# A change to a kernel

A Trainium2 kernel in raw Bass. Each change is traced through the code before it is run; then its result is given, and at the end why.

## The inputs

From the reference program:

~~~python
kernel_name = 'mk_macaron_d1_jaxref_r8_17dc33'
~~~

The reference program's inputs, by name, type and shape:

~~~text
L0_attn_x: float32 [8, 512, 128]
L0_attn_W_attn: float32 [384, 128]
L0_attn_W_proj: float32 [128, 128]
L0_attn_lora_attn_A: float32 [128, 64]
L0_attn_lora_attn_B: float32 [64, 384]
L0_attn_lora_proj_A: float32 [128, 64]
L0_attn_lora_proj_B: float32 [64, 128]
L0_attn_bn_gamma: float32 [384]
L0_attn_bn_beta: float32 [384]
L0_ffn_gate_w: float32 [32, 128]
L0_ffn_gate_up_w: float32 [32, 128, 128]
L0_ffn_down_w: float32 [32, 128, 64]
~~~

## The kernel

This version passes the check below. Parts that the changes do not touch are left out, as marked.

~~~python
from contextlib import ExitStack
import numpy as np
import concourse.bass as bass
from concourse import mybir
F32 = mybir.dt.float32
F32R = mybir.dt.float32r
ALU = mybir.AluOpType
ACT = mybir.ActivationFunctionType
AX_X = mybir.AxisListType.X
P = 128
TILES = 4
CHUNK = TILES * P
CHUNKS = 8
EXPERTS = 32
# ... lines 15 to 18 left out
MASKED = -1e30
# ... lines 20 to 28 left out
        self.ahead, self.main = ahead, main
def after(eng, sem, value):
    if not isinstance(value, int) or value > 0:
        eng.wait_ge(sem, value)
def hold(eng, sem, value):
    if isinstance(value, int):
        after(eng, sem, value)
    else:
        eng.wait_ge(sem, value)
        eng.nop(nofuse=True)
def rows(x_sb, c):
    return x_sb[:, TILES * c:TILES * c + TILES, :] if isinstance(c, int) else x_sb[:, bass.ds(TILES * c, TILES), :]
def setup_phase(ctx, nc, d, w, x_sb, bank, qkv):
    def sem(name):
        return ctx.enter_context(nc.semaphore(name))
# ... lines 44 to 66 left out
    const_step = sem("const_step")
# ... lines 68 to 70 left out
    steps = {"gate": -1, "gu0": -1, "gu1": 0, "dn0": 1, "gu2": 2, "lora": 3, "gu3": 4, "dn1": 5, "gu4": 6,
# ... lines 72 to 75 left out
    def sync(sp):
# ... lines 77 to 83 left out
        sp.dma_start(x_sb[:, 0:TILES, :], d["x"][0].rearrange("(n p) h -> p n h", p=P)).then_inc(x_in[0], 16)
        gu(0)
        gu(1)
        sp.dma_start(x_sb[:, TILES:2 * TILES, :], d["x"][1].rearrange("(n p) h -> p n h", p=P)).then_inc(x_in[1], 16)
# ... lines 88 to 99 left out
    def loads(act):
        act.dma_start(gate_nat, d["gate"]).then_inc(gate_in, 16)
        for dst, src in ((attn_nat, d["W_attn"].rearrange("(m p) c -> p m c", p=P)), (proj_nat, d["W_proj"]),
# ... lines 103 to 105 left out
            act.dma_start(dst, src).then_inc(small_in, 16)
# ... lines 107 to 111 left out
    def scalar(act, name):
        act.wait_ge(turned, number[name])
        if name[:2] == "gu":
            for t, hi, lo in halves(int(name[2])):
                i = act.activation(hi, t, ACT.Copy)
        elif name[:2] == "dn":
            q = int(name[2])
            i = act.activation(w["d_hi"][:, 4 * q:4 * q + 4, :].rearrange("p a b -> p (a b)"), b, ACT.Copy)
        elif name == "gate":
            i = act.activation(w["r_hi"][:], b[:, 0:EXPERTS], ACT.Copy)
        elif name == "lora":
            act.activation(la_at, b[0:EDIM, 0:P], ACT.Copy)
            i = act.activation(lp_at, b[0:EDIM, P:2 * P], ACT.Copy)
        elif name == "attn":
            act.activation(w["gamma_beta"][:], b[:, 3 * P:3 * P + 6], ACT.Copy)
            i = act.activation(w["qkv_t"][:], b[:, 0:3 * P], ACT.Copy)
        elif name == "delta":
            i = act.activation(delta, b[:, 0:3 * P], ACT.Copy)
        elif name == "projm":
            i = act.activation(projm_t, b[:, 0:P], ACT.Copy)
        elif name == "comb":
            i = act.activation(w["out_t"][:], b[:, 0:P], ACT.Copy)
        i.then_inc(copied, 1)
    def vector(dve, name):
        dve.wait_ge(copied, number[name])
        if name[:2] == "gu":
            for t, hi, lo in halves(int(name[2])):
                i = dve.tensor_tensor(lo, t, hi.bitcast(F32), ALU.subtract)
        elif name[:2] == "dn":
            q = int(name[2])
            s = slice(4 * q, 4 * q + 4)
            i = dve.tensor_tensor(w["d_lo"][:, s, :].rearrange("p a b -> p (a b)"), b,
                                  w["d_hi"][:, s, :].bitcast(F32).rearrange("p a b -> p (a b)"), ALU.subtract)
        elif name == "gate":
            i = dve.tensor_tensor(w["r_lo"][:], b[:, 0:EXPERTS], w["r_hi"][:].bitcast(F32), ALU.subtract)
        elif name == "delta":
            qkv_t = w["qkv_t"][:].rearrange("c (r j) -> c r j", j=3)
            i = dve.tensor_tensor(qkv_t, delta.rearrange("c (j r) -> c r j", j=3), qkv_t, ALU.add)
        else:
            i = dve.memset(w["nothing"][:], 0.0)
        i.then_inc(passed, 1)
    def gpsimd(pool):
        pool.memset(w["ident"][:], 0.0).then_inc(const_step, 1)
        pool.wait_ge(const_step, 1)
        pool.affine_select(out=w["ident"][:], in_=w["ident"][:], compare_op=ALU.not_equal, fill=1.0, base=0,
# ... lines 157 to 167 stand in the diff
        ident = w["ident"]
        if name == "gate":
            pe.wait_ge(const_step, 2)
            pe.wait_ge(gate_in, 16)
        after(pe, passed, number[name] - 1)
        if name[:2] == "gu":
            q = int(name[2])
            pe.wait_ge(gu_in[q], 16)
            for j in range(4):
                i = pe.transpose(b[:, j * P:j * P + P], gu_nat[:, 4 * q + j, :], ident[:])
        elif name[:2] == "dn":
            q = int(name[2])
            pe.wait_ge(dn_in[q], 16)
            for e in range(4):
                n = 4 * q + e
                i = pe.transpose(b[:, e * P:e * P + P], dn_nat[:, n * P:n * P + P], ident[:])
        elif name == "gate":
            i = pe.transpose(b[:, 0:EXPERTS], gate_nat, ident[0:EXPERTS, 0:EXPERTS])
        elif name == "lora":
            pe.wait_ge(small_in, 16 * 8)
            pe.transpose(b[0:EDIM, 0:P], la_a, ident[:])
            i = pe.transpose(b[0:EDIM, P:2 * P], lp_a, ident[:])
        elif name == "attn":
            for m in range(3):
                pe.transpose(b[:, m * P:m * P + P], attn_nat[:, m, :], ident[:])
            i = pe.transpose(b[:, 3 * P:3 * P + 6], bn_nat, ident[0:6, 0:6])
        elif name == "delta":
            for j in range(3):
                i = pe.matmul(b[:, j * P:j * P + P], la_b[:, j * P:j * P + P], la_at, start=True, stop=True)
        elif name == "projm":
            pe.matmul(b[:, 0:P], proj_nat, ident[:], start=True, stop=False)
            i = pe.matmul(b[:, 0:P], lp_b, lp_at, start=False, stop=True)
        elif name == "comb":
            i = pe.matmul(b[:, 0:P], proj_nat, projm_t, start=True, stop=True)
        i.then_inc(turned, 1)
    setup = Phase(tensor, scalar, vector, gpsimd, sync)
    setup.steps, setup.loads, setup.x_in, setup.const_step = steps, loads, x_in, const_step
    return setup
def ffn_buffers(ctx, nc):
    def sb(name, shape, dt=F32):
        return ctx.enter_context(nc.sbuf_tensor(name, shape, dt))
# ... lines 209 to 214 stand in the diff
    return dict(
        ln_f=ln_set("lnf"), ln_q=ln_set("lnq"),
        x_t=sb("x_t", [P, 2, 2, CHUNK], F32R),
        comb_t=sb("comb_t", [EXPERTS, CHUNK]),
        share=sb("share", [P, 2, GROUP, CHUNK]),
        scaled=sb("scaled", [P, 2, CHUNK]), hid=sb("hid", [P, 2, CHUNK]),
# ... lines 221 to 231 stand in the diff
    hid_hi, hid_lo, y_sb, top, wsum, winv = buf["hid_hi"], buf["hid_lo"], buf["y_sb"], buf["top"], buf["wsum"], buf["winv"]
    logits, rest, z, chosen, th = buf["logits"], buf["rest"], buf["z"], buf["chosen"], buf["th"]
    den, den_inv, num, wt, wn = buf["den"], buf["den_inv"], buf["num"], buf["wt"], buf["wn"]
    if qkv:
        x2_t, v_t = qkv["x2_t"], qkv["v_t"]
# ... lines 237 to 247 left out
    y_made = sem("y_made")
    misc_ready = sem("misc_ready")
    misc_read = sem("misc_read")
# ... lines 251 to 263 left out
    proj_stats_made = sem("proj_stats_made")
    stored = sem("stored")
    GATE_BANK, UP_BANK, Y_BANK, MISC_BANK = 0, 2, 4, 7
# ... lines 267 to 275 stand in the diff
        if not isinstance(c, int):
            return True
        return c >= 1 if step[2] == PREV else c <= CHUNKS - 2
    def before(c):
        if isinstance(c, int) and c < 1:
            return 0 if c < 0 else N_NEXT
        if isinstance(c, int) and c == CHUNKS:
            return before(c - 1) + N_PREV
        return 2 * N_NEXT + (c - 1) * (N_NEXT + N_PREV)
    def count(name, c):
        return before(c) + ([s[0] for s in STEPS if there(s, c)].index(name) + 1)
    def on_chunks(eng, slot):
        for p in range(PAIRS):
            slot(0, 0, p)
        with eng.Fori(0, (CHUNKS - 2) // UNROLL) as k:
# ... lines 291 to 293 left out
        for p in range(PAIRS):
            slot(CHUNKS - 1, (CHUNKS - 1) % 2, p)
    def steps_at(c, p, late):
# ... lines 297 to 305 stand in the diff
        return isinstance(c, int) and c == 0
    def tensor(pe):
        ident = w["ident"]
        def three(dst, hi, lo, x_hi, x_lo, start, stop):
            pe.matmul(dst, hi, x_hi, start=start, stop=False)
            pe.matmul(dst, hi, x_lo, start=False, stop=False)
            return pe.matmul(dst, lo, x_hi, start=False, stop=stop)
        def down(c, p):
            g = PAIRS * c + p
            if p == 0:
                after(pe, y_made, c)
            after(pe, hi_made, g + 1)
            after(pe, lo_made, g + 1)
            b = p % HSPLIT
            three(y_bank, w["d_hi"][:, p, :], w["d_lo"][:, p, :], hid_hi[:, b, :], hid_lo[:, b, :],
# ... lines 321 to 328 stand in the diff
                    last = pe.transpose(misc[:, i * P:i * P + P], y_sb[:, i * P:i * P + P], ident[:])
            elif name in ("turn_x", "turn_n"):
                ln, k = (ln_f, c + 2) if name == "turn_x" else (ln_q, c)
                after(pe, ln["xn_made"], k)
                for i in range(TILES):
                    last = pe.transpose(misc[:, i * P:i * P + P], ln["xn"][:, i, :], ident[:])
            elif name == "route":
                for i in range(TILES):
                    s = slice(i * P, i * P + P)
                    o = misc[:, i * EXPERTS:(i + 1) * EXPERTS]
                    pe.matmul(o, x_t[:, nxt, 0, s], w["r_hi"][:], start=True, stop=False)
                    pe.matmul(o, x_t[:, nxt, 1, s], w["r_hi"][:], start=False, stop=False)
# ... lines 341 to 347 stand in the diff
                    last = pe.transpose(misc[0:EXPERTS, i * P:i * P + P], wn[:, i, :], ident[:])
            elif name == "turn_v":
                for i in range(TILES):
                    last = pe.transpose(misc[:, i * P:i * P + P], v_t[:, i * P:i * P + P], ident[:])
            last.then_inc(misc_ready, 1)
        def slot(c, par, p):
# ... lines 354 to 356 left out
            if p == 0:
                after(pe, misc_read, before(c))
            after(pe, scaled_made, g - 1)
            three(bank[:, UP_BANK + b, :], w["u_hi"][:, p, :], w["u_lo"][:, p, :],
                  x_hi, x_lo, True, True).then_inc(up_ready, 1)
            after(pe, hid_made, g - 1)
            three(bank[:, GATE_BANK + b, :], w["g_hi"][:, p, :], w["g_lo"][:, p, :],
# ... lines 364 to 372 left out
        def ahead(*names):
            for name in names:
                if name in SETUP:
                    setup.tensor(pe, name)
                else:
                    step(name, -1, 1)
# ... lines 379 to 384 left out
        return Parts(ahead, main)
    def scalar(act):
        def copy_y(c):
            after(act, down_done, PAIRS * c)
            if isinstance(c, int) and c == CHUNKS:
                act.wait_ge(misc_ready, count("add", c - 1))
            act.activation(y_sb[:], y_bank, ACT.Copy).then_inc(y_made, 1)
        def read(name, c, par):
            n = count(name, c)
            nxt = 1 - par
            if name == "turn_x":
                after(act, misc_ready, n)
                act.activation(x_t[:, nxt, 0, :], misc, ACT.Copy).then_inc(misc_half, 1)
            elif name == "turn_w":
                after(act, misc_ready, n)
                after(act, comb_stored, 16 * (c + 1))
                act.activation(comb_t[:], misc[0:EXPERTS, :], ACT.Copy).then_inc(misc_read, 1)
            elif name == "turn_n":
                after(act, misc_ready, n)
# ... lines 404 to 414 stand in the diff
                               ACT.Copy).then_inc(misc_read, 1)
        def split_hi(g, p):
# ... lines 417 to 422 stand in the diff
        def slot(c, par, p):
            g = PAIRS * c + p
            for name in setup_at(c, p - 1):
                setup.scalar(act, name)
            for name in steps_at(c, p, 1):
# ... lines 428 to 435 stand in the diff
            if not (is_first(c) and p == 0):
                split_hi(g - 1, (p - 1) % PAIRS)
        def ahead(*names):
# ... lines 439 to 444 stand in the diff
                    read(name, -1, 1)
        def main():
# ... lines 447 to 452 stand in the diff
    def vector(dve):
        def ln_stats(ln, chunk, k, also=None):
            if also is not None:
                hold(dve, misc_read, also)
            elif setup and isinstance(chunk, int) and chunk < 2:
                dve.wait_ge(setup.x_in[chunk], 16)
            x = rows(x_sb, chunk)
            for i in range(TILES):
                last = dve.bn_stats(ln["stats"][:, i, :], x[:, i, :])
            last.then_inc(ln["stats_made"], 1)
            hold(dve, ln["stats_made"], k + 1)
# ... lines 464 to 476 stand in the diff
                for i in range(TILES):
                    last = dve.match_replace(rest[:, i, :], top[:, i, :], logits[:, i, :], MASKED)
                last.then_inc(rest_made, 1)
# ... lines 480 to 482 left out
            after(dve, misc_ready, count("route", c))
            dve.tensor_copy(logits[:].rearrange("p a b -> p (a b)"),
                            misc[:, 0:TILES * EXPERTS]).then_inc(misc_read, 1)
            hold(dve, misc_read, count("route", c))
            for i in range(TILES):
                last = dve.max(top[:, i, :], logits[:, i, :])
            last.then_inc(top_made, 1)
            after(dve, top_made, k + 1)
            dve.tensor_tensor(z[:], logits[:], top[:, :, 0:1].to_broadcast([P, TILES, EXPERTS]),
                              ALU.subtract).then_inc(z_made, 1)
        def weigh(c, part):
            k = c + 1
            if part == 0:
                after(dve, th_made, k + 1)
                dve.tensor_scalar(den[:], th[:], -1.0, 1.0, ALU.mult, ALU.add).then_inc(den_made, 1)
                after(dve, chosen_made, k + 1)
                dve.scalar_tensor_tensor(out=num[:], in0=th[:], scalar=1.0, in1=chosen[:],
# ... lines 500 to 512 stand in the diff
                dve.scalar_tensor_tensor(out=wn[:], in0=wt[:], scalar=0.5,
                                         in1=winv[:].to_broadcast([P, TILES, EXPERTS]),
                                         op0=ALU.mult, op1=ALU.mult).then_inc(wn_made, 1)
        def read(name, c, par):
            n = count(name, c)
            nxt = 1 - par
            if name == "add":
                x = rows(x_sb, c - 1)
                after(dve, misc_ready, n)
                dve.tensor_tensor(x, misc.rearrange("p (a b) -> p a b", a=TILES), x,
                                  ALU.add).then_inc(misc_read, 1)
            elif name == "turn_x":
                after(dve, misc_half, c + 2)
                dve.tensor_tensor(x_t[:, nxt, 1, :], misc, x_t[:, nxt, 0, :].bitcast(F32),
                                  ALU.subtract).then_inc(misc_read, 1)
            elif name == "route":
                pick(c, 0)
            elif name in ("q", "k", "v"):
                m = "qkv".index(name)
# ... lines 532 to 538 stand in the diff
            for name in setup_at(c, p - 1):
                setup.vector(dve, name)
            for name in steps_at(c, p, 1):
                read(name, c, par)
            follows = not isinstance(c, int) or c < CHUNKS - 1
            if follows and p == 0:
# ... lines 545 to 561 stand in the diff
            after(dve, up_ready, g + 1)
            after(dve, hid_made, g - 1)
            dve.tensor_tensor(scaled[:, b, :], bank[:, UP_BANK + b, :],
                              share[:, p // GROUP % 2, p % GROUP, :], ALU.mult).then_inc(scaled_made, 1)
            after(dve, scaled_made, g + 1)
            after(dve, silu_made, g + 1)
            after(dve, lo_made, g - 1)
            dve.tensor_tensor(hid[:, b, :], bank[:, GATE_BANK + b, :], scaled[:, b, :],
                              ALU.mult).then_inc(hid_made, 1)
# ... lines 571 to 581 stand in the diff
                    pick(-1, 1)
                elif name in SETUP:
                    setup.vector(dve, name)
                else:
                    read(name, -1, 1)
        def main():
            on_chunks(dve, slot)
# ... lines 589 to 595 stand in the diff
    def gpsimd(pool):
        def rstd(ln, k):
            after(pool, ln["mv_made"], k + 1)
# ... lines 599 to 610 stand in the diff
                               hid_hi[:, p % HSPLIT, :].bitcast(F32), ALU.subtract).then_inc(lo_made, 1)
        def ahead():
            rstd(ln_f, 0)
        def main():
            on_chunks(pool, slot)
            if qkv:
                rstd(ln_q, CHUNKS - 1)
        return Parts(ahead, main)
    def sync(sp):
        def send_comb(k, par):
            hold(sp, misc_read, count("turn_w", k - 1))
            sp.dma_start(comb_d[par], comb_t[:]).then_inc(comb_stored, 16)
        def spread(c, par, q):
            if q == 0:
                hold(sp, comb_stored, 16 * (c + 1))
            hold(sp, scaled_made, PAIRS * c + GROUP * (q - 1))
# ... lines 627 to 630 left out
        def store(c):
            hold(sp, misc_read, count("add", c))
            dst = out[c - 1] if isinstance(c, int) else out[bass.ds(c - 1, 1)].rearrange("a t h -> (a t) h")
            sp.dma_start(dst.rearrange("(n p) h -> p n h", p=P), rows(x_sb, c - 1)).then_inc(stored, 16)
        def chunk(c, par):
# ... lines 636 to 657 left out
    phase.misc_read, phase.steps, phase.proj_stats_made = misc_read, before(CHUNKS) + N_PREV, proj_stats_made
    return phase
def attention_phase(ctx, nc, w, x_sb, bank, buf, qkv, before_it):
    def sb(name, shape, dt=F32):
        return ctx.enter_context(nc.sbuf_tensor(name, shape, dt))
    def sem(name):
        return ctx.enter_context(nc.semaphore(name))
# ... lines 665 to 673 left out
    out_v = sb("out_v", [P, P])
    shift_row = sb("shift_row", [P, P])
    q_n, k_n, y_sb = qkv["x2_t"], qkv["v_t"], buf["y_sb"]
# ... lines 677 to 686 left out
    shift_made = sem("shift_made")
# ... lines 688 to 697 left out
    y_ready = sem("y_ready")
    y_made = sem("y_made")
# ... lines 700 to 715 stand in the diff
        return not isinstance(b, int) or b + 1 < CHUNKS
    def has_last(b):
# ... lines 718 to 726 stand in the diff
        def turn(b, j):
            if j == 0:
                after(pe, exp_made, TILES * b + TILES)
            after(pe, (even_made, odd_made)[j % 2], 2 * b + j // 2)
            for i in range(j, TILES):
                last = pe.transpose(bank[:, T_BANK + j % 2, i * P:i * P + P], probs[:, i, j * P:j * P + P],
                                    w["ident"][:])
            last.then_inc(t_ready, 1)
        def scores(b, i):
# ... lines 736 to 740 left out
            if i:
                pe.matmul(bank[:, i, 0:i * P], q_n[:, i * P:n], k_n[:, 0:i * P], start=True, stop=True)
            pe.matmul(bank[:, i, i * P:n], q_n[:, i * P:n], k_n[:, i * P:n], start=True, stop=False)
            pe.matmul(bank[:, i, i * P:n], w["ident_b"][:], w["causal_b"][:], start=False,
                      stop=True).then_inc(s_ready, 1)
        def part(b):
            if runs(b):
                turn(b, 0)
# ... lines 749 to 757 stand in the diff
                scores(b + 1, 0)
                scores(b + 1, 1)
            if runs(b):
                turn(b, 2)
                turn(b, 3)
# ... lines 763 to 780 stand in the diff
        def exps(b, i):
            after(act, low_made, TILES * b + i + 1)
# ... lines 783 to 785 left out
            act.activation(probs[:, i, 0:n], bank[:, i, 0:n], ACT.Exp, scale=-1.0, bias=low[:, i:i + 1],
                           accum_out=psum_row[:, i:i + 1]).then_inc(exp_made, 1)
        def odd(b, j):
            after(act, t_ready, TILES * b + j + 1)
            after(act, y_ready, b)
            act.activation(probs_t[:, j, j * P:CHUNK], bank[:, T_BANK + 1, j * P:CHUNK],
                           ACT.Copy).then_inc(odd_made, 1)
        def part(b):
            if scored(b):
                hold(act, s_ready, TILES * (b + 1))
                act.activation(q_n[:], flat(qkv["q"], b + 1), ACT.Identity, scale=q_scale[:],
                               bias=q_shift[:]).then_inc(q_made, 1)
            if runs(b):
                odd(b, 1)
            if scored(b):
                exps(b + 1, 0)
                exps(b + 1, 1)
            if runs(b):
                odd(b, 3)
            if scored(b):
                exps(b + 1, 2)
                exps(b + 1, 3)
            if runs(b):
# ... lines 809 to 817 stand in the diff
        last.then_inc(bn_step, 1)
        dve.wait_ge(bn_rstd_made, 1)
        col = lambda t: t[:].rearrange("p (a b) -> p a b", b=1)
        dve.tensor_tensor(col(bn_scale), w["gamma_beta"][:, 0:3].rearrange("p (a b) -> p a b", b=1), bn_rstd[:], ALU.mult).then_inc(bn_step, 1)
        dve.wait_ge(bn_step, 2)
        dve.tensor_tensor(col(bn_mean), bn_mv[:, :, 0:1], col(bn_scale), ALU.mult).then_inc(bn_step, 1)
        dve.wait_ge(bn_step, 3)
        dve.tensor_tensor(bn_shift[:], w["gamma_beta"][:, 3:6], bn_mean[:], ALU.subtract).then_inc(bn_step, 1)
        dve.wait_ge(bn_step, 4)
        dve.tensor_scalar(q_scale[:], bn_scale[:, 0:1], -SCALE, None, ALU.mult).then_inc(bn_step, 1)
        dve.tensor_scalar(q_shift[:], bn_shift[:, 0:1], -SCALE, None, ALU.mult).then_inc(bn_step, 1)
        dve.tensor_scalar(out_v[:], w["out_t"][:], bn_scale[:, 2:3], None, ALU.mult).then_inc(bn_step, 1)
# ... lines 830 to 832 left out
        def even(b, j):
            after(dve, t_ready, TILES * b + j + 1)
            after(dve, y_ready, b)
            dve.tensor_copy(probs_t[:, j, j * P:CHUNK], bank[:, T_BANK, j * P:CHUNK]).then_inc(even_made, 1)
        def lows(b, i):
            after(dve, s_ready, TILES * b + i + 1)
            after(dve, exp_made, TILES * (b - 1) + i + 1)
            dve.tensor_reduce(low[:, i:i + 1], bank[:, i, 0:i * P + P], AX_X, ALU.min).then_inc(low_made, 1)
        def part(b):
            if scored(b):
                after(dve, s_ready, TILES * (b + 1))
                dve.tensor_scalar(k_n[:], flat(qkv["k"], b + 1), bn_scale[:, 1:2], bn_shift[:, 1:2],
                                  ALU.mult, ALU.add).then_inc(k_made, 1)
            if runs(b):
                even(b, 0)
            if has_last(b):
                dve.wait_ge(shift_added, 1)
                hold(dve, o_ready, b)
# ... lines 851 to 857 stand in the diff
            if runs(b):
                after(dve, exp_made, TILES * b + TILES)
                after(dve, x_done, b)
                dve.reciprocal(inv_row[:], psum_row[:]).then_inc(inv_made, 1)
            if scored(b):
                lows(b + 1, 0)
                lows(b + 1, 1)
            if runs(b):
                even(b, 2)
            if scored(b):
# ... lines 868 to 875 stand in the diff
        pool.wait_ge(bn_ve_made, 1)
        pool.tensor_tensor(bn_rstd[:], bn_ve[:], w["neg_half"][:, 0:3, :], ALU.pow).then_inc(bn_rstd_made, 1)
        def copy_v(b):
            hold(pool, y_ready, b)
            pool.tensor_copy(v_n[:], rows(qkv["v"], b)).then_inc(v_made, 1)
        pool.wait_ge(before_it.misc_read, before_it.steps)
        copy_v(0)
        pool.wait_ge(shift_made, 1)
        pool.tensor_tensor(x_sb[:], x_sb[:], shift_row[:].rearrange("p (a b) -> p a b", a=1)
                           .to_broadcast([P, TILES * CHUNKS, P]), ALU.add).then_inc(shift_added, 1)
        with pool.Fori(1, CHUNKS) as b:
            copy_v(b)
    phase = Phase(tensor, scalar, vector, gpsimd, None)
    phase.x_done = x_done
    return phase
def build(nc, x, W_attn, W_proj, lora_attn_A, lora_attn_B, lora_proj_A, lora_proj_B, gamma, beta, gate, gate_up,
          down, out):
    d = {"x": x, "W_attn": W_attn, "W_proj": W_proj, "lora_attn_A": lora_attn_A, "lora_attn_B": lora_attn_B,
         "lora_proj_A": lora_proj_A, "lora_proj_B": lora_proj_B, "gamma": gamma, "beta": beta, "gate": gate,
         "gate_up": gate_up, "down": down}
    with ExitStack() as ctx:
        def sb(name, shape, dt=F32):
            return ctx.enter_context(nc.sbuf_tensor(name, shape, dt))
        bank = ctx.enter_context(nc.psum_tensor("bank", [P, 8, CHUNK], F32))
        x_sb = sb("x_sb", [P, CHUNKS * TILES, P])
        w = {n: sb(n, [P, PAIRS, P], F32R) for n in ("g_hi", "g_lo", "u_hi", "u_lo", "d_hi", "d_lo")}
        w |= {n: sb(n, [P, EXPERTS], F32R) for n in ("r_hi", "r_lo")}
        w |= {"qkv_t": sb("qkv_t", [P, 3 * P]), "nothing": sb("nothing", [P, 1]), "out_t": sb("out_t", [P, P]), "ident": sb("ident", [P, P]),
# ... lines 904 to 910 stand in the diff
        buf = ffn_buffers(ctx, nc)
# ... lines 912 to 919 stand in the diff
            ffn_a.sync(sp).main()
            ffn_c.sync(sp).main()
        @block.gpsimd
        def _(pool):
            setup.gpsimd(pool)
            a, c = ffn_a.gpsimd(pool), ffn_c.gpsimd(pool)
            a.ahead()
            a.main()
            attn.gpsimd(pool)
            c.ahead()
            c.main()
        @block.scalar
# ... lines 932 to 965 stand in the diff
        "L0_ffn_gate_w", "L0_ffn_gate_up_w", "L0_ffn_down_w"]
def kernel(**inputs):
# ... lines 968 to 980 left out
~~~

## The check

Each version is built for the chip and then run in the instruction-level simulator with its race detector on. The run must end, and the outputs must be finite and agree with the reference within bounds. A version can fail by a data race, a semaphore race, a deadlock, NaN or inf, wrong values, a read of memory that it has not written, or a refusal by the build. The simulator fills memory that was never written with NaN and refuses most reads of bytes that still belong to an earlier tile. The race detector takes semaphore waits and drains, with what follows from them, as order. Queue order serves between TensorE's matmuls and transposes, except in the row-tile case below; on another engine it does not order a compute instruction's write after an earlier compute instruction's read, whatever the distance. It also counts as data races, when nothing orders them, two engines on one PSUM bank and 32-partition quadrant, reads included; two matmuls from different row tiles of one tiling mode into one bank and quadrant; and two Pool instructions in which different Q7 cores both read or both write the same 16 partitions, the cores being counted from each operand's start partition. A wait on an engine's compute instruction covers its earlier compute instructions. Most reads of SBUF or PSUM bytes last written under another tensor's name are refused, padding included.

## Change 1, to the kernel above

~~~diff
--- before.py
+++ after.py
@@ -157,11 +157,12 @@
                            pattern=[[-1, P]], channel_multiplier=1).then_inc(const_step, 1)
         pool.memset(w["neg_half"][:], -0.5).then_inc(const_step, 1)
         pool.memset(w["eps"][:], EPS).then_inc(const_step, 1)
+        pool.memset(w["zero"][:], 0.0).then_inc(const_step, 1)
         pool.memset(causal, 0.0).then_inc(const_step, 1)
-        pool.wait_ge(const_step, 5)
+        pool.wait_ge(const_step, 6)
         pool.affine_select(out=causal, in_=causal, compare_op=ALU.is_ge, fill=-MASKED, base=0,
                            pattern=[[-1, P]], channel_multiplier=1).then_inc(const_step, 1)
-        pool.wait_ge(const_step, 6)
+        pool.wait_ge(const_step, 7)
         pool.tensor_copy(w["causal_b"][:], causal).then_inc(const_step, 1)
         pool.tensor_copy(w["ident_b"][:], w["ident"][:]).then_inc(const_step, 1)
     def tensor(pe, name):
@@ -209,6 +210,7 @@
     def ln_set(name):
         return {"stats": sb(f"{name}_stats", [P, TILES, 6]), "mv": sb(f"{name}_mv", [P, TILES, 2]),
                 "ve": sb(f"{name}_ve", [P, TILES, 1]), "rstd": sb(f"{name}_rstd", [P, TILES, 1]),
+                "shift": sb(f"{name}_shift", [P, TILES, 1]),
                 "xn": sb(f"{name}_xn", [P, TILES, P])}
     small = {n: sb(n, [P, TILES, EXPERTS]) for n in
              ("logits", "rest", "z", "chosen", "th", "den", "den_inv", "num", "wt", "wn")}
@@ -221,11 +223,12 @@
         hid_hi=sb("hid_hi", [P, HSPLIT, CHUNK], F32R), hid_lo=sb("hid_lo", [P, HSPLIT, CHUNK], F32R),
         y_sb=sb("y_sb", [P, CHUNK]), top=sb("top", [P, TILES, TOPK]),
         wsum=sb("wsum", [P, TILES, 1]), winv=sb("winv", [P, TILES, 1]), **small)
-def ffn_phase(ctx, nc, tag, w, x_sb, bank, buf, qkv=None, setup=None, out=None):
+def ffn_phase(ctx, nc, tag, w, x_sb, bank, buf, qkv=None, setup=None, final=None, out=None):
     def sem(name):
         return ctx.enter_context(nc.semaphore(f"{name}_{tag}"))
     def ln_sems(name):
-        return {n: sem(f"{name}_{n}") for n in ("stats_made", "mv_made", "ve_made", "rstd_made", "xn_made")}
+        return {n: sem(f"{name}_{n}") for n in ("stats_made", "mv_made", "ve_made", "rstd_made",
+                                                "prod_made", "shift_made", "xn_made")}
     ln_f = buf["ln_f"] | ln_sems("lnf")
     ln_q = buf["ln_q"] | ln_sems("lnq") if qkv else None
     x_t, comb_t, share, scaled, hid = buf["x_t"], buf["comb_t"], buf["share"], buf["scaled"], buf["hid"]
@@ -267,9 +270,10 @@
     y_bank = bank[:, Y_BANK, :]
     misc = bank[:, MISC_BANK, :]
     NEXT, PREV = 1, -1
-    STEPS = [("turn_x", 3, NEXT), ("route", 4, NEXT), ("add", 5, PREV), ("turn_w", 9, NEXT)]
-    STEPS += [("turn_n", 10, PREV), ("q", 11, PREV), ("k", 12, PREV), ("v", 13, PREV),
+    STEPS = [("turn_x", 3, NEXT), ("route", 4, NEXT), ("add", 5, PREV), ("turn_w", 10, NEXT)]
+    STEPS += [("turn_n", 11, PREV), ("q", 12, PREV), ("k", 12, PREV), ("v", 13, PREV),
               ("turn_v", 14, PREV)] if qkv else []
+    PROJ_BANK = {"q": MISC_BANK, "k": 6, "v": 5}
     N_NEXT = sum(s[2] == NEXT for s in STEPS)
     N_PREV = len(STEPS) - N_NEXT
     def there(step, c):
@@ -297,9 +301,6 @@
         return [s[0] for s in STEPS if s[1] == p - late and there(s, c)]
     SETUP = setup.steps if setup else {}
     last_steps = [s[0] for s in STEPS if s[2] == PREV]
-    OWN = {"q": GATE_BANK, "k": GATE_BANK + 1, "v": UP_BANK}
-    def proj_bank(name, c):
-        return bank[:, OWN[name], :] if isinstance(c, int) and c == CHUNKS else misc
     def setup_at(c, p):
         return [n for n, at in SETUP.items() if at == p >= 0] if is_first(c) else []
     def is_first(c):
@@ -321,8 +322,7 @@
                   p == 0, p == PAIRS - 1).then_inc(down_done, 1)
         def step(name, c, par):
             nxt = 1 - par
-            own = isinstance(c, int) and c == CHUNKS and name in OWN
-            after(pe, misc_read, count("turn_n", c) if own else count(name, c) - 1)
+            after(pe, misc_read, count("turn_n", c) if name in ("k", "v") else count(name, c) - 1)
             if name == "add":
                 after(pe, y_made, c)
                 for i in range(TILES):
@@ -341,7 +341,8 @@
                     last = pe.matmul(o, x_t[:, nxt, 0, s], w["r_lo"][:], start=False, stop=True)
             elif name in "qkv":
                 m = "qkv".index(name)
-                last = pe.matmul(bank[:, OWN[name], :] if own else misc, w["qkv_t"][:, m * P:m * P + P], x2_t[:], start=True, stop=True)
+                last = pe.matmul(bank[:, PROJ_BANK[name], :], w["qkv_t"][:, m * P:m * P + P], x2_t[:],
+                                 start=True, stop=True)
             elif name == "turn_w":
                 after(pe, wn_made, c + 2)
                 for i in range(TILES):
@@ -404,11 +405,11 @@
                 act.activation(x2_t[:], misc, ACT.Copy).then_inc(misc_read, 1)
             elif name in ("q", "k"):
                 hold(act, proj_stats_made, 3 * (c - 1) + "qkv".index(name) + 1)
-                act.activation(rows(qkv[name], c - 1).rearrange("p a b -> p (a b)"), proj_bank(name, c),
+                act.activation(rows(qkv[name], c - 1).rearrange("p a b -> p (a b)"), bank[:, PROJ_BANK[name], :],
                                ACT.Copy).then_inc(misc_read, 1)
             elif name == "v":
                 after(act, proj_stats_made, 3 * (c - 1) + 3)
-                act.activation(v_t[:], proj_bank(name, c), ACT.Copy).then_inc(misc_read, 1)
+                act.activation(v_t[:], bank[:, PROJ_BANK[name], :], ACT.Copy).then_inc(misc_read, 1)
             elif name == "turn_v":
                 hold(act, misc_ready, n)
                 act.activation(rows(qkv["v"], c - 1).rearrange("p a b -> p (a b)"), misc,
@@ -417,6 +418,13 @@
             after(act, hid_made, g + 1)
             after(act, down_done, g + 1 - HSPLIT)
             act.activation(hid_hi[:, p % HSPLIT, :], hid[:, p % 2, :], ACT.Copy).then_inc(hi_made, 1)
+        def ln_apply(ln, chunk, k):
+            hold(act, ln["shift_made"], k + 1)
+            x = rows(x_sb, chunk)
+            for i in range(TILES):
+                last = act.activation(ln["xn"][:, i, :], x[:, i, :], ACT.Identity, scale=ln["rstd"][:, i, :],
+                                      bias=ln["shift"][:, i, :])
+            last.then_inc(ln["xn_made"], 1)
         def tanh_z(k):
             after(act, z_made, k + 1)
             act.activation(th[:], z[:], ACT.Tanh, scale=0.5).then_inc(th_made, 1)
@@ -428,8 +436,13 @@
                 read(name, c, par)
             if p == LAG and not is_first(c):
                 copy_y(c)
-            if p == 6 and (not isinstance(c, int) or c < CHUNKS - 1):
+            follows = not isinstance(c, int) or c < CHUNKS - 1
+            if follows and p == 2:
+                ln_apply(ln_f, c + 1, c + 1)
+            if follows and p == 6:
                 tanh_z(c + 1)
+            if qkv and not is_first(c) and p == 10:
+                ln_apply(ln_q, c - 1, c - 1)
             after(act, gate_ready, g + 1)
             gate_bank = bank[:, GATE_BANK + p % 2, :]
             act.activation(gate_bank, gate_bank, ACT.Silu).then_inc(silu_made, 1)
@@ -439,6 +452,8 @@
             for name in names:
                 if name == "tanh":
                     tanh_z(0)
+                elif name == "apply":
+                    ln_apply(ln_f, 0, 0)
                 elif name in SETUP:
                     setup.scalar(act, name)
                 else:
@@ -447,6 +462,8 @@
             on_chunks(act, slot)
             split_hi(PAIRS * CHUNKS - 1, PAIRS - 1)
             copy_y(CHUNKS)
+            if qkv:
+                ln_apply(ln_q, CHUNKS - 1, CHUNKS - 1)
             for name in last_steps:
                 read(name, CHUNKS, CHUNKS % 2)
         return Parts(ahead, main)
@@ -464,13 +481,6 @@
             for i in range(TILES):
                 last = dve.bn_aggr(ln["mv"][:, i, :], ln["stats"][:, i, :])
             last.then_inc(ln["mv_made"], 1)
-        def ln_apply(ln, chunk, k):
-            hold(dve, ln["rstd_made"], k + 1)
-            x = rows(x_sb, chunk)
-            for i in range(TILES):
-                last = dve.tensor_scalar(ln["xn"][:, i, :], x[:, i, :], ln["mv"][:, i, 0:1],
-                                         ln["rstd"][:, i, :], ALU.subtract, ALU.mult)
-            last.then_inc(ln["xn_made"], 1)
         def pick(c, part):
             k = c + 1
             if part == 1:
@@ -500,13 +510,12 @@
                                          op0=ALU.add, op1=ALU.mult).then_inc(num_made, 1)
                 after(dve, den_made, k + 1)
                 dve.reciprocal(den_inv[:], den[:]).then_inc(den_inv_made, 1)
-            elif part == 1:
+            else:
                 after(dve, num_made, k + 1)
                 after(dve, den_inv_made, k + 1)
                 dve.tensor_tensor(wt[:], num[:], den_inv[:], ALU.mult).then_inc(wt_made, 1)
                 after(dve, wt_made, k + 1)
                 dve.tensor_reduce(wsum[:], wt[:], AX_X, ALU.add).then_inc(wsum_made, 1)
-            else:
                 after(dve, wsum_made, k + 1)
                 dve.reciprocal(winv[:], wsum[:]).then_inc(winv_made, 1)
                 after(dve, winv_made, k + 1)
@@ -532,7 +541,7 @@
                 hold(dve, misc_ready, n)
                 at = c - 1 + CHUNKS * m
                 dst = w["proj_stats"][:, at, :] if isinstance(at, int) else w["proj_stats"][:, bass.ds(at, 1), :]
-                dve.bn_stats(dst, proj_bank(name, c)).then_inc(proj_stats_made, 1)
+                dve.bn_stats(dst, bank[:, PROJ_BANK[name], :]).then_inc(proj_stats_made, 1)
         def slot(c, par, p):
             g = PAIRS * c + p
             b = p % 2
@@ -545,17 +554,13 @@
                 ln_stats(ln_f, c + 1, c + 1)
             if setup and is_first(c) and p == PAIRS - 1:
                 dve.wait_ge(setup.x_in[2], 16)
-            if follows and p == 2:
-                ln_apply(ln_f, c + 1, c + 1)
             if follows and p == 6:
                 pick(c, 1)
-            if follows and p in (7, 8, 9):
-                weigh(c, p - 7)
+            if follows and p in (8, 9):
+                weigh(c, p - 8)
             if qkv and not is_first(c):
-                if p == 6:
+                if p == 7:
                     ln_stats(ln_q, c - 1, c - 1, count("add", c))
-                if p == 8:
-                    ln_apply(ln_q, c - 1, c - 1)
             if p % GROUP == 0:
                 q = p // GROUP
                 after(dve, share_in[q % 2], 32 * (2 * c + q // 2 + 1))
@@ -571,11 +576,11 @@
         def ahead(*names):
             for name in names:
                 if name == "stats":
+                    if final is not None:
+                        dve.wait_ge(final, 1)
                     ln_stats(ln_f, 0, 0)
-                elif name == "apply":
-                    ln_apply(ln_f, 0, 0)
                 elif name == "weigh":
-                    for part in range(3):
+                    for part in range(2):
                         weigh(-1, part)
                 elif name == "route":
                     pick(-1, 0)
@@ -589,7 +594,6 @@
             read("add", CHUNKS, 0)
             if qkv:
                 ln_stats(ln_q, CHUNKS - 1, CHUNKS - 1, count("add", CHUNKS))
-                ln_apply(ln_q, CHUNKS - 1, CHUNKS - 1)
                 for name in ("q", "k", "v"):
                     read(name, CHUNKS, 0)
         return Parts(ahead, main)
@@ -599,12 +603,16 @@
             pool.tensor_tensor(ln["ve"][:], ln["mv"][:, :, 1:2], w["eps"][:], ALU.add).then_inc(ln["ve_made"], 1)
             after(pool, ln["ve_made"], k + 1)
             pool.tensor_tensor(ln["rstd"][:], ln["ve"][:], w["neg_half"][:], ALU.pow).then_inc(ln["rstd_made"], 1)
+            after(pool, ln["rstd_made"], k + 1)
+            pool.tensor_tensor(ln["ve"][:], ln["mv"][:, :, 0:1], ln["rstd"][:], ALU.mult).then_inc(ln["prod_made"], 1)
+            after(pool, ln["prod_made"], k + 1)
+            pool.tensor_tensor(ln["shift"][:], w["zero"][:], ln["ve"][:], ALU.subtract).then_inc(ln["shift_made"], 1)
         def slot(c, par, p):
             g = PAIRS * c + p
             follows = not isinstance(c, int) or c < CHUNKS - 1
             if follows and p == 0:
                 rstd(ln_f, c + 1)
-            if qkv and not is_first(c) and p == 6:
+            if qkv and not is_first(c) and p == 7:
                 rstd(ln_q, c - 1)
             after(pool, hi_made, g + 1)
             pool.tensor_tensor(hid_lo[:, p % HSPLIT, :], hid[:, p % 2, :],
@@ -700,16 +708,21 @@
     o_ready = sem("o_ready")
     inv_made = sem("inv_made")
     x_done = sem("x_done")
-    T_BANK, Y_BANK, O_BANK = 4, 6, 7
-    y_bank = bank[:, Y_BANK, :]
-    o_bank = bank[:, O_BANK, :]
+    T_BANK, Y_BANK = 4, 6
+    y_bank = o_bank = bank[:, Y_BANK, :]
     SCALE = float(P) ** -0.5
-    def on_rows(eng, part):
+    def on_rows(eng, part, ahead):
         for b in (-1, 0, 1):
             part(b)
-        with eng.Fori(2, CHUNKS - 1) as b:
+        ahead("row 0 final")
+        with eng.Fori(2, CHUNKS - 2) as b:
             part(b)
+        ahead("part 5 done")
+        part(CHUNKS - 2)
+        ahead("part 6 done")
         part(CHUNKS - 1)
+        ahead("part 7 done")
+        part(CHUNKS)
     def runs(b):
         return not isinstance(b, int) or 0 <= b < CHUNKS
     def scored(b):
@@ -718,9 +731,7 @@
         return not isinstance(b, int) or b >= 1
     def flat(t, b):
         return rows(t, b).rearrange("p a b -> p (a b)")
-    def out_bank(b):
-        return bank[:, 0, :] if isinstance(b, int) and b == CHUNKS else o_bank
-    def tensor(pe):
+    def tensor(pe, ahead):
         pe.wait_ge(before_it.misc_read, before_it.steps)
         pe.wait_ge(bn_step, 9)
         pe.matmul(o_bank[:, 0:P], v_shift[:], w["out_t"][:], start=True, stop=True).then_inc(shift_ready, 1)
@@ -749,9 +760,8 @@
                 turn(b, 1)
             if has_last(b):
                 after(pe, y_made, b)
-                after(pe, x_done, b - 1)
                 for i in range(TILES):
-                    last = pe.matmul(out_bank(b)[:, i * P:i * P + P], y_sb[:, i * P:i * P + P], out_v[:],
+                    last = pe.matmul(o_bank[:, i * P:i * P + P], y_sb[:, i * P:i * P + P], out_v[:],
                                      start=True, stop=True)
                 last.then_inc(o_ready, 1)
             if scored(b):
@@ -763,18 +773,19 @@
             if scored(b):
                 scores(b + 1, 2)
                 scores(b + 1, 3)
+            if isinstance(b, int) and b == CHUNKS - 2:
+                ahead("in part 6")
             if runs(b):
                 after(pe, v_made, b + 1)
-                after(pe, y_made, b)
+                after(pe, x_done, b)
                 for j in range(TILES):
                     after(pe, (even_made, odd_made)[j % 2], 2 * b + j // 2 + 1)
                     last = pe.matmul(y_bank[:, j * P:CHUNK], v_n[:, j, :], probs_t[:, j, j * P:CHUNK],
                                      start=(j == 0), stop=True, skip_group_check=(j > 0))
                 last.then_inc(y_ready, 1)
         pe.wait_ge(shift_made, 1)
-        on_rows(pe, part)
-        return part
-    def scalar(act):
+        on_rows(pe, part, ahead)
+    def scalar(act, ahead):
         act.wait_ge(shift_ready, 1)
         act.activation(shift_row[:], o_bank[:, 0:P], ACT.Copy).then_inc(shift_made, 1)
         act.wait_ge(bn_step, 9)
@@ -809,9 +820,8 @@
                 after(act, y_ready, b + 1)
                 after(act, o_ready, b)
                 act.activation(y_sb[:], y_bank, ACT.Copy).then_inc(y_made, 1)
-        on_rows(act, part)
-        return part
-    def vector(dve):
+        on_rows(act, part, ahead)
+    def vector(dve, ahead):
         dve.wait_ge(before_it.proj_stats_made, 3 * CHUNKS)
         for m in range(3):
             last = dve.bn_aggr(bn_mv[:, m, :], w["proj_stats"][:, m * CHUNKS:(m + 1) * CHUNKS, :])
@@ -851,7 +861,7 @@
                 hold(dve, inv_made, b)
                 x = rows(x_sb, b - 1)
                 for i in range(TILES):
-                    last = dve.scalar_tensor_tensor(out=x[:, i, :], in0=out_bank(b)[:, i * P:i * P + P],
+                    last = dve.scalar_tensor_tensor(out=x[:, i, :], in0=o_bank[:, i * P:i * P + P],
                                                     scalar=inv_row[:, i:i + 1], in1=x[:, i, :],
                                                     op0=ALU.mult, op1=ALU.add)
                 last.then_inc(x_done, 1)
@@ -868,8 +878,7 @@
                 lows(b + 1, 2)
                 lows(b + 1, 3)
         dve.wait_ge(before_it.misc_read, before_it.steps)
-        on_rows(dve, part)
-        return part
+        on_rows(dve, part, ahead)
     def gpsimd(pool):
         pool.wait_ge(bn_step, 1)
         pool.tensor_tensor(bn_ve[:], bn_mv[:, :, 1:2], w["eps"][:, 0:3, :], ALU.add).then_inc(bn_ve_made, 1)
@@ -904,7 +913,7 @@
               "ident_b": sb("ident_b", [P, P], mybir.dt.bfloat16),
               "causal_b": sb("causal_b", [P, P], mybir.dt.bfloat16),
               "gamma_beta": sb("gamma_beta", [P, 6]),
-              "eps": sb("eps", [P, TILES, 1]), "neg_half": sb("neg_half", [P, TILES, 1]),
+              "eps": sb("eps", [P, TILES, 1]), "zero": sb("zero", [P, TILES, 1]), "neg_half": sb("neg_half", [P, TILES, 1]),
               "proj_stats": sb("proj_stats", [P, 3 * CHUNKS, 6])}
         qkv = {n: sb(f"{n}_all", [P, CHUNKS * TILES, P]) for n in "qkv"}
         qkv |= {"x2_t": sb("x2_t", [P, CHUNK]), "v_t": sb("v_t", [P, CHUNK])}
@@ -912,8 +921,10 @@
         setup = setup_phase(ctx, nc, d, w, x_sb, bank, qkv)
         ffn_a = ffn_phase(ctx, nc, "a", w, x_sb, bank, buf, qkv=qkv, setup=setup)
         attn = attention_phase(ctx, nc, w, x_sb, bank, buf, qkv, ffn_a)
-        ffn_c = ffn_phase(ctx, nc, "c", w, x_sb, bank, buf, out=out)
+        ffn_c = ffn_phase(ctx, nc, "c", w, x_sb, bank, buf, final=attn.x_done, out=out)
         block = ctx.enter_context(nc.Block())
+        def between(parts, steps):
+            return lambda place: parts.ahead(*steps.get(place, ()))
         @block.sync
         def _(sp):
             setup.sync(sp)
@@ -932,34 +943,27 @@
         def _(act):
             a, c = ffn_a.scalar(act), ffn_c.scalar(act)
             setup.loads(act)
-            a.ahead("gate", "turn_x", "gu0", "tanh", "turn_w")
+            a.ahead("apply", "gate", "turn_x", "gu0", "tanh", "turn_w")
             a.main()
-            part = attn.scalar(act)
-            c.ahead("turn_x", "tanh")
-            part(CHUNKS)
-            c.ahead("turn_w")
+            attn.scalar(act, between(c, {"row 0 final": ["apply"], "part 5 done": ["turn_x"],
+                                         "part 6 done": ["tanh"], "part 7 done": ["turn_w"]}))
             c.main()
         @block.vector
         def _(dve):
-            dve.wait_ge(setup.const_step, 4)
+            dve.wait_ge(setup.const_step, 5)
             a, c = ffn_a.vector(dve), ffn_c.vector(dve)
-            a.ahead("stats", "gate", "apply", "turn_x", "gu0", "route", "weigh")
+            a.ahead("stats", "gate", "turn_x", "gu0", "route", "weigh")
             a.main()
-            part = attn.vector(dve)
-            c.ahead("stats", "apply", "turn_x", "route")
-            part(CHUNKS)
-            c.ahead("weigh")
+            attn.vector(dve, between(c, {"row 0 final": ["stats"], "part 5 done": ["turn_x"],
+                                         "part 6 done": ["route"], "part 7 done": ["weigh"]}))
             c.main()
         @block.tensor
         def _(pe):
             a, c = ffn_a.tensor(pe), ffn_c.tensor(pe)
             a.ahead("gate", "turn_x", "gu0", "route", "turn_w")
             a.main()
-            part = attn.tensor(pe)
-            pe.wait_ge(attn.x_done, CHUNKS - 1)
-            c.ahead("turn_x", "route")
-            part(CHUNKS)
-            c.ahead("turn_w")
+            attn.tensor(pe, between(c, {"part 5 done": ["turn_x"], "in part 6": ["route"],
+                                        "part 7 done": ["turn_w"]}))
             c.main()
 _INS = ["L0_attn_x", "L0_attn_W_attn", "L0_attn_W_proj", "L0_attn_lora_attn_A", "L0_attn_lora_attn_B",
         "L0_attn_lora_proj_A", "L0_attn_lora_proj_B", "L0_attn_bn_gamma", "L0_attn_bn_beta",
~~~

### Trace

1. Hunks in order.
- Setup: Pool memsets new `w["zero"]`; the later `const_step` waits become 6 and 7.
- `ln_set` gains `shift`; `ffn_phase` gains `final` and the semaphores `prod_made`, `shift_made`.
- STEPS: turn_w to 10, turn_n 11, q and k 12. `PROJ_BANK` puts q in bank 7, k in 6, v in 5; `proj_bank` goes.
- PE `step`: k and v wait for `count("turn_n", c)`.
- ACT: reads from `PROJ_BANK`; gains `ln_apply` (`Identity`, scale `rstd`, bias `shift`) at p==2, at p==10, in `ahead` and at the tail of `main`.
- DVE: loses `ln_apply`; weigh is two parts at p 8 and 9; ln_q stats move to p==7; `final` is waited in "stats".
- Pool `rstd`: adds a product into `ve`, then `shift`; the ln_q call moves to p==7.
- Attention: `o_bank` joins bank 6; `on_rows` takes `ahead` places; the PE y matmul waits on `x_done`.
- Build: zero tile; `final=attn.x_done`; `between` spreads phase c's ahead steps over the attention rows. The Pool block is not in the diff.

2. Constants. Pool's increments are: ident memset 1, affine_select 2, neg_half 3, eps 4, zero 5, causal 6. The wait for 6 precedes the causal select (7), and the wait for 7 precedes the copies. DVE waits 5. `zero` is written by Pool under its own name, and `wait_ge(const_step, 6)` orders that write before Pool's later `rstd`. In agreement.

3. Pool chain: is the reuse of `ve` ordered? The pow reads `ve` and increments `rstd_made`. The product overwrites `ve` after `after(pool, ln["rstd_made"], k + 1)`. `shift` is written after `prod_made`. For the next k, Pool waits on `mv_made`, an increment by DVE, which comes after DVE's turn_x read; that waits `misc_half` from ACT, which waits `misc_ready` from PE, which waits `xn_made`, which follows ACT's `hold(act, ln["shift_made"], k + 1)`. So the old reads of `ve`, `mv`, `rstd` and `shift` all precede the next writes. For ln_q the same path closes through DVE's `hold(dve, misc_ready, n)` on q. The waits that went with the removed DVE block are thus replaced.

4. Operands of ACT `ln_apply`: scale and bias are [P,1] SBUF tiles, the per-partition pointer form that the Trainium skill's page "ScalarE: Activation LUTs" gives. x·rstd + (0 − mean·rstd) is the normalised value. Legal and correct.

5. Projection banks in phase a. FFN uses banks 0–3, 4 and 7, so its other steps leave 5 and 6 alone. For c=1, PE writes k to bank 6 after turn_n is read. From c=2 on, the previous user of bank 6 is k of the chunk before, whose ACT read has an earlier `misc_read` count. The increments for q, k and v all come from ACT in that order, so the count stays unambiguous. DVE's bn_stats and ACT's copy of one bank are ordered by `proj_stats_made`. turn_v returns to bank 7 only after `count(name, c) - 1`, which covers q's read. `x2_t` is rewritten after a later `misc_ready`, which follows the PE reads. The setup bank's choice is left out; its uses belong to chunk 0 and to the ahead steps before it.

6. Phase a start. ACT now begins with "apply", needing `shift_made` 1. Pool reaches `a.ahead()` straight after `setup.gpsimd`, and DVE's "stats" comes first in its list. No dependency on ACT's "gate" lies in that chain. It proceeds. Within a chunk: DVE stats at p=0, Pool `rstd` at p=0, ACT apply at p=2, PE turn_x at p=3; ln_q: 7, 7, 10, 11. Each producer sits in the same slot as its consumer or in an earlier one.

7. Shared bank 6 in attention. In part(b) PE writes o of row b−1 after `y_made` ≥ b, so ACT has copied y out. DVE reads o and raises `x_done` to b; the y matmul waits `after(pe, x_done, b)`. ACT's next read waits `y_ready` b+1. The users alternate in order; the shift product is read before `shift_made`, for which PE waits.

8. Question: can the early steps of phase c be fed in the middle of attention? ACT runs parts −1, 0, 1, then `ahead("row 0 final")`, which is `["apply"]`: `ln_apply(ln_f, 0, 0)` with `hold(act, ln["shift_made"], k + 1)`, a wait for 1 on phase c's own semaphore. DVE at the same place runs "stats": `x_done` is 1 after part(1), so `mv_made` of phase c becomes 1. That half is fed.

9. The other half is Pool. `shift_made` of phase c is raised to 1 only by `rstd(ln_f, 0)` in phase c's `ahead()`. The printed Pool block, untouched, runs `a.ahead()`, `a.main()`, `attn.gpsimd(pool)`, `c.ahead()`, `c.main()`. `attn.gpsimd` ends with:
`with pool.Fori(1, CHUNKS) as b:` / `copy_v(b)`, where `copy_v` does `hold(pool, y_ready, b)`.
With CHUNKS = 8 the loop covers b = 1..7, so Pool must see `y_ready` ≥ 7 before it computes that `rstd`.

10. Values. PE raises `y_ready` once per part with `runs(b)`: part 0 gives 1, part 1 gives 2, and so on to part 6 giving 7. When ACT stands after part(1), `y_ready` can be at most 2 unless part 2 finishes on PE. Part 2's y matmul for j=1 waits `odd_made` ≥ 2·2+0+1 = 5. `odd_made` comes only from ACT's `odd(b, j)`, two per row: after part(1) it is 4. ACT's `odd(2, 1)` is in the Fori behind the hold.

11. So ACT waits for `shift_made` 1; Pool stands in copy_v(3), waiting for `y_ready` 3; PE in part 2 waits for `odd_made` 5; ACT is the only producer of that. ACT's queue is strict FIFO by the Trainium skill's page "PSUM — Partial Sum Buffer", and the engine cannot step past its own wait. The cycle is closed on every schedule. `hold` with an int calls `after`, and the value 1 is positive, so the wait is really issued.

12. Remaining places. "turn_x" after part 5 on ACT, PE and DVE, "route" inside part 6 and turn_w at the end lie behind the stalled point and cannot be reached. The old placement ran c's turn_x after part 7, past `y_ready` 7, so Pool could arrive; that slack is what the new place gives up.

13. Weighing: constants, Pool reuse, projection banks and bank 6 come out ordered, and no earlier race shows in the printed lines. The cycle of steps 9–11 is certain and met after attention row 1. The forecast is a deadlock in the run.

Verdict before the run: it deadlocks (chance of passing: 3 in 100).

### Result

The version deadlocked.

~~~text
DeadlockException: Deadlock detected!
simulate(): machine quiescent with 9 timeline(s) still parked — deadlock:
  Core 0: ACT waits for PL, PL waits for PE, PE waits for ACT.
  The program has branches, so an instruction said to be still to come may never run.
  Core 0: ACT is stuck at I-1716 (Activation, kernel.py:425): lnf_shift_made_c (Sem189) is 0 and must be >= 1. PL I-660 (TensorTensor, kernel.py:609) would add 1, but comes 8 instructions after I-641, where PL is stuck; 3 more instructions would add to it.
  Core 0: PL is stuck at I-641 (EventSemaphore, just before kernel.py:889): y_ready (Sem179) is 2 and must be >= 3. PE I-5863 (Matmult, kernel.py:783) would add 1, but comes 25 instructions after I-5821, where PE is stuck; 2 more instructions would add to it.
  Core 0: PE is stuck at I-5821 (EventSemaphore, just before kernel.py:754): q_made (Sem170) is 3 and must be >= 4. ACT I-1737 (Activation, kernel.py:807) would add 1, but comes 9 instructions after I-1716, where ACT is stuck; 1 more instruction would add to it.
  Core 0: SP is stuck at I-183 (DMACopy, kernel.py:630): misc_read_c (Sem204) is 0 and must be >= 3. ACT I-1824 (Activation, kernel.py:402) would add 1, but comes 57 instructions after I-1716, where ACT is stuck; 15 more instructions 
~~~

## Trying a fix

Steps 9 to 11 found it: ACT holds on lnf_shift_made_c >= 1, Pool's rstd lies behind y_ready >= 3 in the copy loop, and PE parks earlier than predicted, on q_made >= 4. Pool must run phase c's rstd after row 2's copy, before row 3's wait.

~~~diff
--- before.py
+++ after.py
@@ -880,5 +880,5 @@
         dve.wait_ge(before_it.misc_read, before_it.steps)
         on_rows(dve, part, ahead)
-    def gpsimd(pool):
+    def gpsimd(pool, ahead):
         pool.wait_ge(bn_step, 1)
         pool.tensor_tensor(bn_ve[:], bn_mv[:, :, 1:2], w["eps"][:, 0:3, :], ALU.add).then_inc(bn_ve_made, 1)
@@ -893,5 +893,8 @@
         pool.tensor_tensor(x_sb[:], x_sb[:], shift_row[:].rearrange("p (a b) -> p a b", a=1)
                            .to_broadcast([P, TILES * CHUNKS, P]), ALU.add).then_inc(shift_added, 1)
-        with pool.Fori(1, CHUNKS) as b:
+        copy_v(1)
+        copy_v(2)
+        ahead()
+        with pool.Fori(3, CHUNKS) as b:
             copy_v(b)
     phase = Phase(tensor, scalar, vector, gpsimd, None)
@@ -937,6 +940,5 @@
             a.ahead()
             a.main()
-            attn.gpsimd(pool)
-            c.ahead()
+            attn.gpsimd(pool, c.ahead)
             c.main()
         @block.scalar
~~~

copy_v(2) needs only y_ready 2, which part(1) supplies. DVE then raises phase c's mv_made without v_made 4, so Pool can raise shift_made and ACT can enter part 2. The loop still copies rows 3 to 7. The remaining risk is a race or a second cycle in the early turn_x, route or turn_w, which never ran; bank 7 and the printed counts look ordered, so a pass is likely. Chance of passing: 85 in 100.

The patched version passed the check.

The run confirms that Pool's new place for `ahead()` feeds ACT and that the early `turn_x`, `route` and `turn_w` pass; the patched version was not run on a chip. The patch cures the fault. It moves the copies of rows 3 to 7 behind phase c's `rstd`. "Pool must run phase c's rstd after row 2's copy" is too strict: DVE's `part(1)` needs no `y_ready` 2, so any place between the shift add and `copy_v(3)` serves.

## Why change 1 failed

The rule comes from the code: an engine's stream stops at a wait, so an increment that stands behind it cannot serve a wait on which it depends. Before the change ACT reached phase c's first step only after `part(7)`, by which time every `y_ready` that Pool's loop wants could be raised. The skill's hang page names unsatisfiable semaphore waits as a cause of hangs, so a chip would hang too (not run).

The trace in hindsight. Steps 8 to 11 decided it: the hold on ACT, Pool's loop and the `y_ready` counts hold.

Step 11 has one false detail: "PE in part 2 waits for `odd_made` 5". PE is parked earlier in part 2, on `q_made`. The count of 5 in step 10 is a correct later condition, and ACT produces both, so the cycle stands. The printed `part(b)` does place `scores(b + 1, 0)` ahead of the y matmul, though the `q_made` wait itself is in no printed line; likely it is among the left-out lines of `scores`.

The patched version keeps the projection banks, the shared bank 6 and the reuse of `ve`, so its pass bears out steps 3, 5 and 7 in the simulator only.

To carry over. When a consumer's step is moved earlier between rows of another phase, find on every producing engine where the matching increment stands, and check that the waits before it need nothing the consumer issues after its own new wait.
